# A change to a kernel

A Trainium2 kernel in raw Bass. Each change is traced through the code before it is run; then its result is given, and at the end why.

## The inputs

From the reference program:

~~~python
kernel_name = 'mk_gnn_preln_d4_gnn_r8_b4bd47'
~~~

The reference program's inputs, by name, type and shape:

~~~text
x: float32 [12500, 64]
src: int32 [200000]
dst: int32 [200000]
edge_attr_32: float32 [200000, 32]
edge_type_9: int32 [200000]
L0_gnn_weights: float32 [3, 18, 64, 64]
L0_gnn_biases: float32 [3, 18, 64]
L1_gnn_W: float32 [768, 64]
L1_gnn_b: float32 [64]
L1_gnn_gamma: float32 [64]
L1_gnn_beta: float32 [64]
L3_gnn_We: float32 [64, 32]
L3_gnn_be: float32 [64]
L3_gnn_W1: float32 [64, 64]
L3_gnn_b1: float32 [64]
L3_gnn_W2: float32 [64, 64]
L3_gnn_b2: float32 [64]
~~~

## The kernel

This version passes the check below. Parts that the changes do not touch are left out, as marked.

~~~python
import concourse.bass as bass
from concourse import mybir
from contextlib import ExitStack
FP32 = mybir.dt.float32
BF16 = mybir.dt.bfloat16
FP16 = mybir.dt.float16
I32 = mybir.dt.int32
ALU = mybir.AluOpType
ACT = mybir.ActivationFunctionType
AX = mybir.AxisListType
P = 128
NODES, F, EDGES, EDGE_F, REL = 12500, 64, 200000, 32, 9
NT = -(-NODES // P)
NPAD = NT * P
LAST = NPAD - 1
TILES = 1568
EPAD = TILES * P
BODY = 16
GRP = 4
PAR = BODY // GRP
ITERS = TILES // BODY
KEYS = NT * REL
KH = KEYS // 2
LANE = 1 << 11
# ... lines 25 to 32 left out
PAD_KEY = 3e38
MID = 6271.5
CH = 7
NCH = NT // CH
REL8 = REL - 1
# ... lines 38 to 44 stand in the diff
def at(i, g):
    return i + g // PAR, g % PAR
def pipeline(eng, *stages):
    depth = len(stages) - 1
    def body(i, first=False, last=False):
# ... lines 50 to 57 left out
    body(0, first=True)
# ... lines 59 to 67 left out
def build(nc, x3, srcL, dstL, dstprev, typeL, attrT, w0, w1, b1r, gam, bet,
          weT, g1T, g1b, g2T, out):
    ctx = ExitStack()
    with ctx:
# ... lines 72 to 74 left out
        def unique(name):
            names[name] = names.get(name, 0) + 1
            return f"{name}_{names[name]}"
        def sem(name):
            return ctx.enter_context(nc.semaphore(name))
        def sems(name, n):
            return [sem(f"{name}{i}") for i in range(n)]
        bank = [ctx.enter_context(nc.psum_tensor(f"bank{i}", [P, 512], FP32)) for i in range(8)]
        htab = [nc.dram_tensor(f"htab{i}", [NPAD, F], FP32).ap() for i in range(3)]
# ... lines 84 to 86 left out
        dst_blocks, src_blocks = (nc.dram_tensor(f"{o}_blocks", [N_BLK, ROW], FP32).ap() for o in ("dst", "src"))
        XF = sb("X", [P, NT * F])
        X = XF[:, :].rearrange("p (a f) -> p a f", f=F)
        HY = sb("HY", [P, 2 * NT * F])
        H = HY[:, 0:NT * F].rearrange("p (a f) -> p a f", f=F)
        Y = HY[:, NT * F:2 * NT * F].rearrange("p (a f) -> p a f", f=F)
        Z = sb("Z", [P, NT * F])
        SQ = Z[:, 0:NT * F].rearrange("p (a f) -> p a f", f=F)
        by_dst, by_src = (
            {"row": sb(f"row_{o}", [P, TILES + BODY], I32), "gate": sb(f"gate_{o}", [P, TILES], BF16),
             "same": sb(f"same_{o}", [P, 1]), "chain": sb(f"chain_{o}", [P, 1]),
             "first_end": sb(f"first_end_{o}", [P, 1], I32)} for o in ("dst", "src"))
        gate_max = sb("gate_max", [P, TILES], BF16)
        same_max, chain_max = sb("same_max", [P, 1]), sb("chain_max", [P, 1])
        lane_base = sb("lane_base", [P, 1])
        lane_sign = sb("lane_sign", [P, 2 * 7])
        ident = sb("ident", [P, P])
        ident_b = sb("ident_b", [P, P], BF16)
        ones = sb("ones", [P, P])
# ... lines 106 to 110 left out
        eps_c = sb("eps_c", [P, 1])
        zero_c = sb("zero_c", [P, 1])
        C = sb("C", [P, NT, 2 * REL])
        col = {n: sb("col_" + n, [P, NT]) for n in
               ("cnt", "deg", "rcnt", "has", "neghas", "rdeg", "amp", "att", "t0", "t1", "mean", "rstd",
                "has_out")}
        end_i = sb("end_i", [P, NT + 2 * CH], I32)
        out_end_i = sb("out_end_i", [P, NT + 2 * CH], I32)
        key_buf = [Z[:, k * LANE:k * LANE + LANE] for k in range(2)]
# ... lines 120 to 140 left out
        with ExitStack() as st:
            def tmp(name, shape, dt=FP32):
                return st.enter_context(nc.sbuf_tensor(unique(name), shape, dt))
# ... lines 144 to 155 left out
            with nc.Block() as block:
                @block.sync
                def _(sp):
                    sp.dma_start(src_i, srcL).then_inc(ldi, 16)
                    sp.dma_start(dst_i, dstL).then_inc(ldi, 16)
                    sp.dma_start(type_i, typeL).then_inc(ldi, 16)
                    sp.dma_start(dstprev_i[:, :], dstprev).then_inc(ldi, 16)
# ... lines 163 to 165 left out
                    def step(ins):
                        ins.then_inc(cst, 1)
                        n[0] += 1
                        pool.wait_ge(cst, n[0])
# ... lines 170 to 198 left out
                def _(dve):
                    n = [0]
                    def step(ins):
                        ins.then_inc(prep, 1)
                        n[0] += 1
# ... lines 204 to 235 left out
                    seen()
# ... lines 237 to 245 stand in the diff
            run = sem("run")
            srt, swap_asked, swapped = sem("so_step"), sem("so_ask"), sem("so_swapped")
            heads_hot, weighed, blk_pe, blocks_out, blocks_found = (
                sem("heads_hot"), sem("weighed"), sem("blk_pe"), sem("blocks_out"), sem("blocks_found"))
            dst_in, dst_kept, dst_read, dst_done = sem("dst_in"), sem("dst_kept"), sem("dst_read"), sem("dst_done")
            blk_in, blk_read, pre_kept, keys_in = (
                sems("blk_in", 2), sem("blk_read"), sem("pre_kept"), sem("keys_in"))
# ... lines 253 to 292 left out
            last = tmp("last", [P, 1], I32)
# ... lines 294 to 300 stand in the diff
                def step(ins):
                    ins.then_inc(srt, 1)
                    n[0] += 1
                def seen():
                    dve.wait_ge(srt, n[0])
                def halves(t, w):
                    v = t.rearrange("p (m u w) -> p m u w", u=2, w=w)
                    return v[:, :, 0, :], v[:, :, 1, :]
                def exchange(outs, ins):
                    seen()
                    step(dve.tensor_tensor(outs[0], ins[0], ins[1], ALU.min))
                    step(dve.tensor_tensor(outs[1], ins[0], ins[1], ALU.max))
                    at[0] ^= 1
                def distance(w):
                    a = at[0]
                    exchange(halves(key_buf[1 - a], w), halves(key_buf[a], w))
                def pairs():
# ... lines 318 to 328 stand in the diff
                    step(dve.tensor_tensor(dst[:, :, 0], lo, hi[:, :, ::-1, :], ALU.min))
                    step(dve.tensor_tensor(dst[:, :, 1], lo[:, :, ::-1, :], hi, ALU.max))
                    at[0] ^= 1
                def flip(k):
                    a = at[0]
                    seen()
                    step(dve.tensor_scalar(key_buf[1 - a], key_buf[a], sign[k], None, ALU.mult))
                    at[0] ^= 1
# ... lines 337 to 341 left out
                def quadrants(bit):
# ... lines 343 to 348 left out
                    step(dve.scalar_tensor_tensor(key_buf[a], key_buf[1 - a], -1.0, key_buf[a], ALU.mult,
                                                  ALU.min))
                def within_lane():
# ... lines 352 to 365 stand in the diff
                step(dve.tensor_tensor(dst[:, 0::2], src[:, 0::2], src[:, 1::2][:, ::-1], ALU.min))
                step(dve.tensor_tensor(dst[:, 1::2], src[:, 0::2][:, ::-1], src[:, 1::2], ALU.max))
# ... lines 368 to 407 left out
            def wide(c, h):
                return col[c][:, h].unsqueeze(2).broadcast_to([P, NT // 2, F])
            def center(dve, step, k):
                h = halves_of_nodes[k]
                step(dve.tensor_reduce(col["t0"][:, h], X[:, h, :], AX.X, ALU.add))
                step(dve.tensor_scalar(col["mean"][:, h], col["t0"][:, h], 1.0 / F, None, ALU.mult))
                step(dve.tensor_tensor(H[:, h, :], X[:, h, :], wide("mean", h), ALU.subtract))
            def spread(dve, step, k):
                dve.wait_ge(ln_a, k + 1)
                step(dve.tensor_reduce(col["t0"][:, halves_of_nodes[k]], SQ[:, halves_of_nodes[k], :], AX.X, ALU.add))
# ... lines 418 to 421 left out
                step(dve.scalar_tensor_tensor(H[:, h, :], H[:, h, :], 0.0, wide("rstd", h), ALU.max, ALU.mult))
# ... lines 423 to 469 left out
                    def step(ins):
                        ins.then_inc(run, 1)
                        n[0] += 1
                        return n[0]
# ... lines 474 to 727 left out
            def tmp(name, shape, dt=FP32):
                return st.enter_context(nc.sbuf_tensor(unique(name), shape, dt))
# ... lines 730 to 736 left out
                    def step(ins):
                        ins.then_inc(nd, 1)
                        nn[0] += 1
                        dve.wait_ge(nd, nn[0])
# ... lines 741 to 767 left out
                    step(dve.tensor_scalar(ta[:, :], col["t0"][:, :], 1e-12, None, ALU.max))
# ... lines 769 to 787 left out
                def _(act):
                    act.wait_ge(nd, 6)
                    act.activation(col["t0"][:, :], col["deg"][:, :], ACT.Ln, bias=1.0).then_inc(nd_act, 1)
# ... lines 791 to 800 left out
        def norm(i, table):
# ... lines 802 to 804 left out
            def wide(c, h):
                return col[c][:, h].unsqueeze(2).broadcast_to([P, NT // 2, F])
            with nc.Block() as block:
                @block.vector
                def _(dve):
                    def step(ins):
                        ins.then_inc(v, 1)
                        n[0] += 1
                        dve.wait_ge(v, n[0])
                    for h in parts:
                        step(dve.tensor_reduce(col["t0"][:, h], X[:, h, :], AX.X, ALU.add))
                        step(dve.tensor_scalar(col["mean"][:, h], col["t0"][:, h], 1.0 / F, None, ALU.mult))
                        step(dve.tensor_tensor(H[:, h, :], X[:, h, :], wide("mean", h), ALU.subtract))
                    for k, h in enumerate(parts):
                        dve.wait_ge(a, a0 + k + 1)
                        step(dve.tensor_reduce(col["t0"][:, h], SQ[:, h, :], AX.X, ALU.add))
                    for k, h in enumerate(parts):
                        dve.wait_ge(a, a0 + k + 3)
# ... lines 823 to 830 stand in the diff
                        act.wait_ge(v, v0 + 3 * k + 3)
                        act.activation(SQ[:, h, :], H[:, h, :], ACT.Square).then_inc(a, 1)
                    for k, h in enumerate(parts):
                        act.wait_ge(v, v0 + 7 + k)
                        act.activation(col["t1"][:, h], col["t0"][:, h], ACT.Sqrt, bias=eps_c[:, :],
                                       scale=1.0 / F).then_inc(a, 1)
# ... lines 837 to 845 left out
        def relational():
# ... lines 847 to 851 left out
            with ExitStack() as st:
                def tmp(name, shape, dt=FP32):
                    return st.enter_context(nc.sbuf_tensor(unique(name), shape, dt))
# ... lines 855 to 877 left out
                with nc.Block() as block:
# ... lines 879 to 955 left out
                    def _(dve):
# ... lines 957 to 1002 left out
                            both(i * 2 + 2, 0)
# ... lines 1004 to 1013 stand in the diff
# ... lines 1014 to 1016 left out
                parts = 2 if with_max else 1
                with nc.Block() as block:
                    @block.tensor
                    def _(pe):
                        for q in range(parts):
                            pe.transpose(bank[0][0:sums, q * P:q * P + P], last[:, q * P:q * P + sums], ident[:, :])
                        for q, gate in enumerate((order["chain"], chain_max)[:parts]):
                            mm = pe.matmul(bank[1][:, q * P:q * P + P], gate[:, :].broadcast_to([P, P]), ident[:, :],
# ... lines 1025 to 1051 stand in the diff
                    @block.gpsimd
                    def _(pool):
# ... lines 1054 to 1117 stand in the diff
                        pipeline(dve, runs)
                    @block.sync
                    def _(sp):
                        def store(i, g):
                            n, b = i * PAR + g, g % 2
                            sp.wait_ge(sum_done, n * GRP + GRP + 1)
# ... lines 1124 to 1128 left out
                        for b in range(2):
                            sp.wait_ge(sent[b], ITERS * PAR // 2 * 16)
                carry_over(r1, 4 * F, Wo[:, 1, GRP - 1, :], by_dst, with_max=True)
        def pna_nodes(table):
            RING = 4
            wl, fetched = sem("pn_wl"), sems("pn_fetched", RING)
            mean_done, ms_done, var_done, std_done = (
# ... lines 1136 to 1156 stand in the diff
                R = tmp("R", [P, RING, CH, 4 * F])
# ... lines 1158 to 1160 left out
                bias = tmp("bias", [P, F])
# ... lines 1162 to 1168 stand in the diff
                var = tmp("var", [P, F])
                fac = tmp("fac", [P, F])
                fac2 = tmp("fac2", [P, F])
# ... lines 1172 to 1179 stand in the diff
                        sp.dma_start(W[:, :, :], w1).then_inc(wl, 16)
                        sp.dma_start(bias[:, :], b1r).then_inc(wl, 16)
                        sp.dma_start(gamma[:, :], gam).then_inc(wl, 16)
                        sp.dma_start(beta[:, :], bet).then_inc(wl, 16)
# ... lines 1184 to 1190 stand in the diff
                    def _(pool):
                        for c in range(NCH):
                            wait(pool, t_done, (c - RING + 1) * CH)
                            for k in range(CH):
                                m = c * CH + k
# ... lines 1196 to 1201 stand in the diff
                        def step(ins):
                            ins.then_inc(bn, 1)
                            n[0] += 1
                            dve.wait_ge(bn, n[0])
                        def means(c):
                            q = c % RING
                            dve.wait_ge(fetched[q], (c // RING + 1) * (CH * 16))
                            dve.tensor_tensor(R[:, q, :, 0:P], R[:, q, :, 0:P],
                                              col["rdeg"][:, nodes(c)].unsqueeze(2).broadcast_to([P, CH, P]), ALU.mult
                                              ).then_inc(mean_done, 1)
# ... lines 1212 to 1218 left out
                        def linear(m, first, end):
# ... lines 1220 to 1232 left out
                            if first <= k < end:
                                dve.wait_ge(y_2, k + 1)
# ... lines 1235 to 1240 stand in the diff
                                                   ALU.add))
                            dve.wait_ge(bn_pe, 1)
                            step(dve.tensor_scalar(mu[:, :], bank[4][:, 0:F], -1.0 / SHIFT_OF, None, ALU.mult))
                            step(dve.tensor_tensor(bias[:, :], bias[:, :], mu[:, :], ALU.add))
                            dve.tensor_tensor(Y[:, nodes(0), :], Y[:, nodes(0), :],
# ... lines 1246 to 1251 stand in the diff
                        means(0)
                        variance(0)
                        for m in range(CH + 2):
# ... lines 1255 to 1279 stand in the diff
                        step(dve.reciprocal(fac2[:, :], fac[:, :]))
                        step(dve.tensor_tensor(fac2[:, :], fac2[:, :], gamma[:, :], ALU.mult))
# ... lines 1282 to 1311 stand in the diff
                        pe.wait_ge(wl, 4 * 16)
                        pe.wait_ge(signed, 1)
                        def transpose(m):
# ... lines 1315 to 1317 left out
                            wait(pe, aT_done, m - 1)
# ... lines 1319 to 1321 left out
                        def product(m):
                            pe.wait_ge(aT_done, m + 1)
                            wait(pe, y_read, m - 3)
                            for h in range(2):
# ... lines 1326 to 1361 stand in the diff
                            act.wait_ge(mean_done, c + 1)
                            wait(act, var_done, (c - 1) * 2)
                            act.activation(ms[:, c % 2, :, :], R[:, c % RING, :, 0:F], ACT.Square).then_inc(ms_done, 1)
# ... lines 1365 to 1373 left out
                        def y_squares(c):
# ... lines 1375 to 1377 left out
                            if c == NCH - 1:
                                act.wait_ge(bn, 4)
                            act.activation(SQ[:, nodes(c), :], Y[:, nodes(c), :], ACT.Square).then_inc(squared, 1)
                        squares(0)
                        roots(0)
                        for m in range(NT):
                            evacuate(m)
# ... lines 1385 to 1417 stand in the diff
            with ExitStack() as st:
                def tmp(name, shape, dt=FP32):
                    return st.enter_context(nc.sbuf_tensor(unique(name), shape, dt))
                win = tmp("win", [P, PAR, GRP], I32)
                G = tmp("G", [P, PAR, GRP, F])
# ... lines 1423 to 1473 left out
            def nodes(c):
                return slice(c * CH, c * CH + CH)
            def per_node(name, c):
                return col[name][:, nodes(c)].unsqueeze(2).broadcast_to([P, CH, F])
            with ExitStack() as st:
                def tmp(name, shape, dt=FP32):
                    return st.enter_context(nc.sbuf_tensor(unique(name), shape, dt))
# ... lines 1481 to 1503 left out
                            dve.tensor_reduce(col["t0"][:, nodes(c)], X[:, nodes(c), :], AX.X, ALU.add
                                              ).then_inc(summed, 1)
                            dve.wait_ge(summed, c + 1)
                            dve.tensor_scalar(col["mean"][:, nodes(c)], col["t0"][:, nodes(c)], 1.0 / F, None, ALU.mult
                                              ).then_inc(means, 1)
                            dve.wait_ge(means, c + 1)
                            dve.tensor_tensor(H[:, nodes(c), :], X[:, nodes(c), :], per_node("mean", c), ALU.subtract
                                              ).then_inc(centered, 1)
                            dve.wait_ge(dev_sq, c + 1)
                            dve.tensor_reduce(col["t0"][:, nodes(c)], SQ[:, nodes(c), :], AX.X, ALU.add
                                              ).then_inc(spread_sq, 1)
# ... lines 1515 to 1517 left out
                            dve.scalar_tensor_tensor(H[:, nodes(c), :], H[:, nodes(c), :], 0.0, per_node("rstd", c),
                                                     ALU.max, ALU.mult).then_inc(normed, 1)
# ... lines 1520 to 1528 left out
                    def _(sp):
                        tv = table.rearrange("(p a) f -> p a f", p=P)
                        for c in range(NCH):
                            sp.wait_ge(normed, c + 1)
                            sp.dma_start(tv[:, nodes(c), :], H[:, nodes(c), :]).then_inc(table_in, 16)
                        sp.wait_ge(table_in, NCH * 16)
# ... lines 1535 to 1540 left out
                def tmp(name, shape, dt=FP32):
                    return st.enter_context(nc.sbuf_tensor(unique(name), shape, dt))
# ... lines 1543 to 1575 left out
                    def _(act):
                        def message(i, g):
                            n, b = i * PAR + g, g % 2
                            act.wait_ge(x_done, n + 1)
                            act.activation(D[:, b, :, :], D[:, b, :, :], ACT.Relu).then_inc(d_done, 1)
                        pipeline(act, message)
# ... lines 1582 to 1635 left out
                def tmp(name, shape, dt=FP32):
                    return st.enter_context(nc.sbuf_tensor(unique(name), shape, dt))
# ... lines 1638 to 1647 left out
                    def _(sp):
                        for t, d in ((W1, g1T), (W2, g2T), (b1, g1b)):
                            sp.dma_start(t[:, :], d).then_inc(wl, 16)
                    @block.gpsimd
                    def _(pool):
                        fetch(pool, r3, win, R, win_ready, fetched)
# ... lines 1654 to 1742 left out
            def _(sp):
                sp.dma_start(out, X[:, :, :]).then_inc(stored, 16)
                sp.wait_ge(stored, 16)
# ... lines 1746 to 1753 left out
    dst = np.asarray(dst)
    dst_flat = np.concatenate([dst, np.full(EPAD - EDGES, LAST, dst.dtype)])
    before = np.concatenate([np.full(1, -1, dst.dtype), dst_flat[TILES - 1:-1:TILES]])
# ... lines 1757 to 1761 left out
    def rows(v):
        return np.broadcast_to(np.asarray(v).reshape(1, F), (P, F))
# ... lines 1764 to 1782 left out
~~~

## The check

Each version is built for the chip and then run in the instruction-level simulator with its race detector on. The run must end, and the outputs must be finite and agree with the reference within bounds. A version can fail by a data race, a semaphore race, a deadlock, NaN or inf, wrong values, a read of memory that it has not written, or a refusal by the build. The simulator fills memory that was never written with NaN and refuses most reads of bytes that still belong to an earlier tile.

## Change 1, to the kernel above

~~~diff
--- before.py
+++ after.py
@@ -38,7 +38,7 @@
 AVG_D_LOG = 2.833
 EPS = 1e-5
 BIG = 1e30
-BN_STEPS = 14
+BN_STEPS = 13
 def wait(eng, s, value):
     if not (isinstance(value, int) and value <= 0):
         eng.wait_ge(s, value)
@@ -237,9 +237,14 @@
                     step(dve.tensor_scalar(lane_sign[:, 0:7], bits_i[:, :], -2.0, 1.0, ALU.mult, ALU.add))
                     seen()
                     step(dve.tensor_tensor(lane_sign[:, 8:14], lane_sign[:, 0:6], lane_sign[:, 1:7], ALU.mult))
-                    step(dve.tensor_copy(key_buf[0][:, 0:TILES], key_f))
-                    for t in key_buf:
-                        step(dve.memset(t[:, TILES:LANE], PAD_KEY))
+                    first = key_buf[0].rearrange("p (j t) -> p j t", t=2)
+                    sign = lane_sign[:, 0:1]
+                    half = LANE // 2
+                    step(dve.tensor_scalar(first[:, :, 0], key_f[:, 0:half], sign, None, ALU.mult))
+                    step(dve.tensor_scalar(first[:, 0:TILES - half, 1], key_f[:, half:TILES], sign, None, ALU.mult))
+                    step(dve.tensor_scalar(first[:, TILES - half:half, 1],
+                                           zero_c[:, 0:1].broadcast_to([P, LANE - TILES]), PAD_KEY, sign,
+                                           ALU.add, ALU.mult))
                     split(src_i, ia, ib)
                     step(dve.scalar_tensor_tensor(by_dst["row"][:, 0:TILES], ia, float(NT), ib, ALU.mult, ALU.add))
                     step(dve.tensor_copy(ident_b[:, :], ident[:, :]))
@@ -294,7 +299,7 @@
             last_id = tmp("last_id", [P, 1], I32)
             heads_copied = (24, 53)
             sign = {n: lane_sign[:, n:n + 1] for n in range(14)}
-            swaps, final = ((1, 5), (0, 6), (1, 5)), 0
+            swaps, final = ((0, 5), (1, 6), (0, 5)), 1
             halves_of_nodes = (slice(0, NT // 2), slice(NT // 2, NT))
             def sort_keys(dve):
                 n, at, swap_no = [0], [0], [0]
@@ -318,11 +323,9 @@
                     a = at[0]
                     exchange((key_buf[1 - a][:, 0::2], key_buf[1 - a][:, 1::2]),
                              (key_buf[a][:, 0::2], key_buf[a][:, 1::2]))
-                def filled(t, w):
-                    return t[:, 0:-(-TILES // w) * w]
                 def mirrored(k):
                     a = at[0]
-                    src, dst = (filled(key_buf[q], 4 * k).rearrange("p (m u j t) -> p m u j t", u=2, j=k, t=2)
+                    src, dst = (key_buf[q].rearrange("p (m u j t) -> p m u j t", u=2, j=k, t=2)
                                 for q in (a, 1 - a))
                     lo, hi = src[:, :, 0], src[:, :, 1]
                     seen()
@@ -352,14 +355,10 @@
                     pairs()
                     for b in range(9, -1, -1):
                         distance(2 << b)
-                def filled_distance(w):
-                    a = at[0]
-                    exchange(halves(filled(key_buf[1 - a], 2 * w), w), halves(filled(key_buf[a], 2 * w), w))
                 for b in range(10):
                     mirrored(1 << b)
                     for d in range(b - 1, -1, -1):
-                        filled_distance(2 << d)
-                flip(0)
+                        distance(2 << d)
                 a = at[0]
                 src, dst = key_buf[a], key_buf[1 - a]
                 seen()
@@ -823,8 +822,6 @@
                         step(dve.reciprocal(col["rstd"][:, h], col["t1"][:, h]))
                         step(dve.scalar_tensor_tensor(H[:, h, :], H[:, h, :], 0.0, wide("rstd", h), ALU.max,
                                                       ALU.mult))
-                    for h in parts:
-                        step(dve.tensor_tensor(X[:, h, :], X[:, h, :], H[:, h, :], ALU.add))
                 @block.scalar
                 def _(act):
                     for k, h in enumerate(parts):
@@ -1004,10 +1001,13 @@
                         both(NT // 2 - 2, 1)
                         both(NT // 2 - 1, 0, last=True)
                         add_mean(NT // 2 - 1, 0)
+        CARRY = ("up", "rows", "joined", "run", "down", "fixed", "put")
+        carried = {s: sem(f"co_{s}") for s in CARRY}
+        carry_counts = {s: 0 for s in CARRY}
         def carry_over(table, width, last, order, with_max=False):
             sums = min(width, P)
-            up, rows_in, joined, run, down, fixed, put = (
-                sem(unique(f"co_{s}")) for s in ("up", "rows", "joined", "run", "down", "fixed", "put"))
+            up, rows_in, joined, run, down, fixed, put = (carried[s] for s in CARRY)
+            before = dict(carry_counts)
             with ExitStack() as st:
                 def tmp(name, shape, dt=FP32):
                     return st.enter_context(nc.sbuf_tensor(unique(name), shape, dt))
@@ -1025,27 +1025,27 @@
                                            start=True, stop=True)
                         mm.then_inc(up, 1)
                         for q in range(parts):
-                            pe.wait_ge(run, q + 2)
+                            pe.wait_ge(run, before["run"] + q + 2)
                             pe.transpose(bank[2 + q][:, 0:sums], total[0:sums, q, 0:P], ident[0:sums, 0:sums]
                                          ).then_inc(down, 1)
                     @block.scalar
                     def _(act):
-                        act.wait_ge(up, 1)
+                        act.wait_ge(up, before["up"] + 1)
                         act.activation(lasts[0:sums, 0:parts * P], bank[0][0:sums, 0:parts * P], ACT.Copy
                                        ).then_inc(joined, 1)
                     @block.vector
                     def _(dve):
                         dve.memset(total[:, :, 0:1], 0.0).then_inc(run, 1)
-                        dve.wait_ge(joined, 1)
+                        dve.wait_ge(joined, before["joined"] + 1)
                         for q, (op0, op1) in enumerate(((ALU.mult, ALU.add), (ALU.add, ALU.max))[:parts]):
-                            dve.wait_ge(run, q + 1)
+                            dve.wait_ge(run, before["run"] + q + 1)
                             dve.tensor_tensor_scan(total[0:sums, q, 1:P + 1], bank[1][0:sums, q * P:q * P + P],
                                                    lasts[0:sums, q * P:q * P + P], 0.0 if q == 0 else -BIG, op0, op1
                                                    ).then_inc(run, 1)
-                        dve.wait_ge(rows_in, 16)
+                        dve.wait_ge(rows_in, before["rows"] + 16)
                         for q, (gate, op0, op1) in enumerate(((order["same"], ALU.mult, ALU.add),
                                                               (same_max, ALU.add, ALU.max))[:parts]):
-                            dve.wait_ge(down, q + 1)
+                            dve.wait_ge(down, before["down"] + q + 1)
                             a = ends[:, q * P:q * P + sums]
                             dve.scalar_tensor_tensor(a, bank[2 + q][:, 0:sums], gate[:, :], a, op0, op1
                                                      ).then_inc(fixed, 1)
@@ -1054,64 +1054,89 @@
                         at = bass.IndirectOffsetOnAxis(order["first_end"][:, 0:1], 0)
                         pool.indirect_dma_start(ends[:, :], None, table, at, bounds_check=EPAD - 1, oob_is_err=True
                                                 ).then_inc(rows_in, 16)
-                        pool.wait_ge(fixed, parts)
+                        pool.wait_ge(fixed, before["fixed"] + parts)
                         pool.indirect_dma_start(table, at, ends[:, :], None, bounds_check=EPAD - 1, oob_is_err=True
                                                 ).then_inc(put, 16)
-                        pool.wait_ge(put, 16)
+                        pool.wait_ge(put, before["put"] + 16)
+            for name, more in (("up", 1), ("rows", 16), ("joined", 1), ("run", 1 + parts), ("down", parts),
+                               ("fixed", parts), ("put", 16)):
+                carry_counts[name] += more
         def pna_edges():
             win_ready, gathered = sem("pe_win_ready"), sems("pe_gathered", PAR)
-            parts_done, sum_done, max_done = sem("pe_parts"), sem("pe_sum"), sem("pe_max")
+            squares_in, signed_in, negative = sem("pe_squares"), sem("pe_signed"), sem("pe_negative")
+            sum_done, max_done = sem("pe_sum"), sem("pe_max")
             sent = sems("pe_sent", 2)
             with ExitStack() as st:
                 def tmp(name, shape, dt=FP32):
                     return st.enter_context(nc.sbuf_tensor(unique(name), shape, dt))
                 win = tmp("win", [P, PAR, GRP], I32)
-                G = tmp("G", [P, PAR, GRP, 3 * F])
+                G = tmp("G", [P, PAR, GRP, F])
+                minus = tmp("minus", [P, P])
                 Wo = tmp("Wo", [P, 2, GRP, 4 * F])
                 out_v = r1.rearrange("(p t) f -> p t f", p=P)
+                def parts(g, h):
+                    return bank[2 * g + h][:, 0:6 * F].rearrange("p (s k f) -> p s k f", s=3, k=2)
                 with nc.Block() as block:
                     @block.gpsimd
                     def _(pool):
                         def gather(i, g):
                             n = i * PAR + g
                             pool.wait_ge(win_ready, n + 1)
-                            wait(pool, max_done, (n - PAR) * GRP + GRP)
+                            wait(pool, signed_in, n - PAR + 1)
+                            wait(pool, squares_in, n - PAR + 1)
                             pool.sem_inc(pool_passed, 1)
                             for k in range(GRP):
                                 pool.indirect_dma_start(
-                                    G[:, g, k, F:2 * F], None, htab[0],
+                                    G[:, g, k, :], None, htab[0],
                                     bass.IndirectOffsetOnAxis(win[:, g, k:k + 1], 0)).then_inc(gathered[g], 16)
                         pipeline(pool, gather)
+                    @block.tensor
+                    def _(pe):
+                        pe.wait_ge(negative, 1)
+                        def signed(i, g):
+                            n = i * PAR + g
+                            pe.wait_ge(gathered[g], i * (GRP * 16) + GRP * 16)
+                            wait(pe, max_done, (n - PAR) * GRP + GRP)
+                            for h in range(2):
+                                x = G[:, g, 2 * h:2 * h + 2, :].rearrange("p k f -> p (k f)")
+                                pe.matmul(bank[2 * g + h][:, 0:2 * F], minus[:, :], x, start=True, stop=True)
+                                mm = pe.matmul(bank[2 * g + h][:, 2 * F:4 * F], ident[:, :], x, start=True, stop=True)
+                            mm.then_inc(signed_in, 1)
+                        pipeline(pe, signed)
                     @block.scalar
                     def _(act):
-                        def parts(i, g):
-                            act.wait_ge(gathered[g], i * (GRP * 16) + GRP * 16)
-                            act.activation(G[:, g, :, 2 * F:3 * F], G[:, g, :, F:2 * F], ACT.Square
-                                           ).then_inc(parts_done, 1)
-                            act.activation(G[:, g, :, 0:F], G[:, g, :, F:2 * F], ACT.Copy, scale=-1.0
-                                           ).then_inc(parts_done, 1)
-                        pipeline(act, parts)
+                        def squares(i, g):
+                            n = i * PAR + g
+                            act.wait_ge(signed_in, n + 1)
+                            for h in range(2):
+                                sq = act.activation(parts(g, h)[:, 2], G[:, g, 2 * h:2 * h + 2, :], ACT.Square)
+                            sq.then_inc(squares_in, 1)
+                        pipeline(act, squares)
                     @block.vector
                     def _(dve):
+                        dve.tensor_scalar(minus[:, :], ident[:, :], -1.0, None, ALU.mult).then_inc(negative, 1)
                         dve.memset(Wo[:, 1, GRP - 1, :], 0.0).then_inc(sum_done, 1)
+                        def halves(v):
+                            return v.rearrange("p (s f) -> p s f", s=2)
                         def sources(n, g):
                             dve.tensor_copy(win[:, g, :], by_dst["row"][:, bass.ds(n * GRP, GRP)]
                                             ).then_inc(win_ready, 1)
                         def runs(i, g):
                             n, b = i * PAR + g, g % 2
-                            dve.wait_ge(parts_done, n * 2 + 2)
+                            dve.wait_ge(signed_in, n + 1)
+                            dve.wait_ge(squares_in, n + 1)
                             wait(dve, sent[b], (i * 2 + g // 2) * 16)
                             sources(n + PAR, g)
                             for k in range(GRP):
                                 before = Wo[:, b, k - 1, :] if k else Wo[:, 1 - b, GRP - 1, :]
-                                t = bass.ds(n * GRP + k, 1)
+                                t, of_k = bass.ds(n * GRP + k, 1), parts(g, k // 2)[:, :, k % 2, :]
                                 dve.wait_ge(sum_done, n * GRP + k + 1)
-                                dve.scalar_tensor_tensor(Wo[:, b, k, 0:2 * F], before[:, 0:2 * F],
-                                                         by_dst["gate"][:, t], G[:, g, k, F:3 * F], ALU.mult, ALU.add
+                                dve.scalar_tensor_tensor(halves(Wo[:, b, k, 0:2 * F]), halves(before[:, 0:2 * F]),
+                                                         by_dst["gate"][:, t], of_k[:, 1:3], ALU.mult, ALU.add
                                                          ).then_inc(sum_done, 1)
                                 wait(dve, max_done, n * GRP + k)
-                                dve.scalar_tensor_tensor(Wo[:, b, k, 2 * F:4 * F], before[:, 2 * F:4 * F],
-                                                         gate_max[:, t], G[:, g, k, 0:2 * F], ALU.add, ALU.max
+                                dve.scalar_tensor_tensor(halves(Wo[:, b, k, 2 * F:4 * F]), halves(before[:, 2 * F:4 * F]),
+                                                         gate_max[:, t], of_k[:, 0:2], ALU.add, ALU.max
                                                          ).then_inc(max_done, 1)
                         for g in range(PAR):
                             sources(g, g)
@@ -1136,21 +1161,19 @@
                 sem("pn_mean"), sem("pn_ms"), sem("pn_var"), sem("pn_std"))
             t_done, aT_done, y_done = sem("pn_t"), sem("pn_aT"), sem("pn_y")
             y_1, y_2, y_read = sem("pn_y1"), sem("pn_y2"), sem("pn_yread")
-            signed, moved, summed, squared = (
-                sem(f"pn_{s}") for s in ("signed", "moved", "summed", "squared"))
-            bn, bn_pe, bn_act = sem("pn_bn"), sem("pn_bn_pe"), sem("pn_bn_act")
-            x_new, means_in, spreads, rooted, turned, centered, normed, normed_act, table_in = (
-                sem(f"pn_{s}") for s in ("x_new", "means_in", "spreads", "rooted", "turned", "centered", "normed", "normed_act",
-                                         "table"))
+            residual, signed, moved, summed, squared, summed_sq = (
+                sem(f"pn_{s}") for s in ("residual", "signed", "moved", "summed", "squared", "summed_sq"))
+            bn, bn_pe, bn_act, scaled = sem("pn_bn"), sem("pn_bn_pe"), sem("pn_bn_act"), sem("pn_scaled")
+            x_new, centered, dev_sq, spread_sq, rooted, normed, table_in = (
+                sem(f"pn_{s}") for s in ("x_new", "centered", "dev_sq", "spread_sq", "rooted", "normed", "table"))
             y_bank = (2, 3, 6, 7)
             WIDE = 2 * CH
             WIDES = NT // WIDE
-            BY_ACT = 8
             SHIFT_OF = CH * P
             def nodes(c):
                 return slice(c * CH, c * CH + CH)
-            def wide(k, first=0):
-                return slice(k * WIDE + first, k * WIDE + WIDE)
+            def wide(k):
+                return slice(k * WIDE, k * WIDE + WIDE)
             with ExitStack() as st:
                 def tmp(name, shape, dt=FP32):
                     return st.enter_context(nc.sbuf_tensor(unique(name), shape, dt))
@@ -1162,7 +1185,7 @@
                 gamma = tmp("gamma", [P, F])
                 beta = tmp("beta", [P, F])
                 accs = tmp("accs", [P, 3, F])
-                junk = tmp("junk", [P, 2, F])
+                S = tmp("S", [P, 2, CH, F])
                 acc = tmp("acc", [P, 2, F])
                 mu = tmp("mu", [P, F])
                 mu_sq = tmp("mu_sq", [P, F])
@@ -1172,8 +1195,8 @@
                 off = tmp("off", [P, F])
                 def wide_nodes(t):
                     return t[:, :].unsqueeze(1).broadcast_to([P, WIDE, F])
-                def per_node(name, k, first):
-                    return col[name][:, wide(k, first)].unsqueeze(2).broadcast_to([P, WIDE - first, F])
+                def per_node(name, k):
+                    return col[name][:, wide(k)].unsqueeze(2).broadcast_to([P, WIDE, F])
                 with nc.Block() as block:
                     @block.sync
                     def _(sp):
@@ -1184,7 +1207,6 @@
                         tv = table.rearrange("(p a) f -> p a f", p=P)
                         for k in range(WIDES):
                             sp.wait_ge(normed, k + 1)
-                            sp.wait_ge(normed_act, k + 1)
                             sp.dma_start(tv[:, wide(k), :], H[:, wide(k), :]).then_inc(table_in, 16)
                         sp.wait_ge(table_in, WIDES * 16)
                     @block.gpsimd
@@ -1196,6 +1218,14 @@
                                 pool.indirect_dma_start(R[:, c % RING, k, :], None, r1,
                                                         bass.IndirectOffsetOnAxis(end_i[:, m:m + 1], 0)
                                                         ).then_inc(fetched[c % RING], 16)
+                        pool.tensor_tensor(X[:, :, :], X[:, :, :], H[:, :, :], ALU.add).then_inc(residual, 1)
+                        pool.wait_ge(bn, BN_STEPS)
+                        for k in range(1, WIDES):
+                            pool.tensor_tensor(Y[:, wide(k), :], Y[:, wide(k), :], wide_nodes(fac2), ALU.mult
+                                               ).then_inc(scaled, 1)
+                            pool.wait_ge(scaled, 2 * k - 1)
+                            pool.tensor_tensor(Y[:, wide(k), :], Y[:, wide(k), :], wide_nodes(off), ALU.add
+                                               ).then_inc(scaled, 1)
                     @block.vector
                     def _(dve):
                         n = [0]
@@ -1235,6 +1265,16 @@
                                 dve.scalar_tensor_tensor(Y[:, k, :], bank[y_bank[k % 4]][:, 0:F],
                                                          col["has"][:, k:k + 1], accs[:, k % 3, :], ALU.mult, ALU.add
                                                          ).then_inc(y_read, 1)
+                        def add_up(c):
+                            dve.wait_ge(y_read, c * CH + CH)
+                            wait(dve, summed, c)
+                            dve.tensor_tensor(S[:, 0, :, :], S[:, 0, :, :], Y[:, nodes(c), :], ALU.add
+                                              ).then_inc(summed, 1)
+                        def add_up_squares(c):
+                            dve.wait_ge(squared, c + 1)
+                            wait(dve, summed_sq, c)
+                            dve.tensor_tensor(S[:, 1, :, :], S[:, 1, :, :], SQ[:, nodes(c), :], ALU.add
+                                              ).then_inc(summed_sq, 1)
                         def shift_all():
                             dve.wait_ge(y_read, CH)
                             step(dve.tensor_reduce(acc[:, 0, :], Y[:, nodes(0), :].rearrange("p a f -> p f a"), AX.X,
@@ -1246,6 +1286,7 @@
                                               mu[:, :].unsqueeze(1).broadcast_to([P, CH, F]), ALU.add
                                               ).then_inc(moved, 1)
                             dve.wait_ge(moved, 1)
+                        dve.memset(S[:, :, :, :], 0.0)
                         dve.wait_ge(wl, 4 * 16)
                         dve.tensor_scalar(W[0:F, 1, :], W[0:F, 1, :], -1.0, None, ALU.mult).then_inc(signed, 1)
                         dve.wait_ge(signed, 1)
@@ -1255,25 +1296,31 @@
                             linear(m, 0, CH)
                             if m == 3:
                                 means(1)
-                            elif m == 5:
                                 variance(1)
                         shift_all()
                         for m in range(CH, NT + 2):
                             linear(m, CH, NT)
-                            c = m // CH + 1
-                            if m % CH == 3 and c < NCH:
-                                means(c)
-                            elif m % CH == 5 and c < NCH:
-                                variance(c)
+                            c = m // CH
+                            if m % CH == 2 and c <= NCH - 1:
+                                add_up(c - 1)
+                            elif m % CH == 3 and c + 1 < NCH:
+                                means(c + 1)
+                            elif m % CH == 4 and c + 1 < NCH:
+                                variance(c + 1)
+                            elif m % CH == 6 and c <= NCH - 1:
+                                add_up_squares(c - 1)
                         dve.wait_ge(y_read, NT)
                         step(dve.tensor_scalar(Y[:, NT - 1, :], Y[:, NT - 1, :], real[:, :], None, ALU.mult))
-                        for q in range(2):
-                            dve.wait_ge(summed, 2 * NCH - 1 + q)
-                            step(dve.tensor_reduce(acc[:, q, :], bank[4 + q][:, 0:CH * F].rearrange("p (a f) -> p f a", f=F),
-                                                   AX.X, ALU.add))
-                        step(dve.tensor_scalar(mu[:, :], acc[:, 0, :], 1.0 / NODES, None, ALU.mult))
+                        add_up(NCH - 1)
+                        add_up_squares(NCH - 1)
+                        dve.wait_ge(summed, NCH)
+                        dve.wait_ge(summed_sq, NCH)
+                        step(dve.tensor_reduce(acc[:, :, :], S[:, :, :, :].rearrange("p s a f -> p s f a"), AX.X,
+                                               ALU.add))
+                        dve.wait_ge(bn_pe, 2)
+                        step(dve.tensor_scalar(mu[:, :], bank[5][:, 0:F], 1.0 / NODES, None, ALU.mult))
                         step(dve.tensor_tensor(mu_sq[:, :], mu[:, :], mu[:, :], ALU.mult))
-                        step(dve.scalar_tensor_tensor(var[:, :], acc[:, 1, :], 1.0 / NODES, mu_sq[:, :], ALU.mult,
+                        step(dve.scalar_tensor_tensor(var[:, :], bank[5][:, F:2 * F], 1.0 / NODES, mu_sq[:, :], ALU.mult,
                                                       ALU.subtract))
                         step(dve.tensor_scalar(var[:, :], var[:, :], 0.0, None, ALU.max))
                         dve.wait_ge(bn_act, 1)
@@ -1282,30 +1329,34 @@
                         step(dve.scalar_tensor_tensor(mu_sq[:, :], mu[:, :], -1.0, fac2[:, :], ALU.mult, ALU.mult))
                         step(dve.tensor_tensor(off[:, :], mu_sq[:, :], beta[:, :], ALU.add))
                         assert n[0] == BN_STEPS, n[0]
-                        def new_x(k):
-                            step(dve.tensor_tensor(Y[:, wide(k), :], Y[:, wide(k), :], wide_nodes(fac2), ALU.mult))
-                            step(dve.tensor_tensor(Y[:, wide(k), :], Y[:, wide(k), :], wide_nodes(off), ALU.add))
+                        step(dve.tensor_tensor(Y[:, wide(0), :], Y[:, wide(0), :], wide_nodes(fac2), ALU.mult))
+                        step(dve.tensor_tensor(Y[:, wide(0), :], Y[:, wide(0), :], wide_nodes(off), ALU.add))
+                        def front(k):
+                            wait(dve, scaled, 2 * k)
                             dve.scalar_tensor_tensor(X[:, wide(k), :], Y[:, wide(k), :], 0.0, X[:, wide(k), :], ALU.max,
                                                      ALU.add).then_inc(x_new, 1)
                             dve.wait_ge(x_new, k + 1)
                             step(dve.tensor_reduce(col["t0"][:, wide(k)], X[:, wide(k), :], AX.X, ALU.add))
-                            dve.tensor_scalar(col["mean"][:, wide(k)], col["t0"][:, wide(k)], 1.0 / F, None, ALU.mult
-                                              ).then_inc(means_in, 1)
+                            step(dve.tensor_scalar(col["mean"][:, wide(k)], col["t0"][:, wide(k)], 1.0 / F, None, ALU.mult))
+                            dve.tensor_tensor(H[:, wide(k), :], X[:, wide(k), :], per_node("mean", k), ALU.subtract
+                                              ).then_inc(centered, 1)
+                        def spread(k):
+                            dve.wait_ge(dev_sq, k + 1)
+                            dve.tensor_reduce(col["t0"][:, wide(k)], SQ[:, wide(k), :], AX.X, ALU.add
+                                              ).then_inc(spread_sq, 1)
                         def scale(k):
-                            dve.wait_ge(means_in, k + 1)
-                            dve.tensor_tensor(H[:, wide(k, BY_ACT), :], X[:, wide(k, BY_ACT), :],
-                                              per_node("mean", k, BY_ACT), ALU.subtract).then_inc(centered, 1)
                             dve.wait_ge(rooted, k + 1)
                             step(dve.reciprocal(col["rstd"][:, wide(k)], col["t1"][:, wide(k)]))
-                            dve.scalar_tensor_tensor(col["t0"][:, wide(k)], col["mean"][:, wide(k)], -1.0,
-                                                     col["rstd"][:, wide(k)], ALU.mult, ALU.mult).then_inc(turned, 1)
                             dve.wait_ge(centered, k + 1)
-                            dve.scalar_tensor_tensor(H[:, wide(k, BY_ACT), :], H[:, wide(k, BY_ACT), :], 0.0,
-                                                     per_node("rstd", k, BY_ACT), ALU.max, ALU.mult).then_inc(normed, 1)
-                        new_x(0)
+                            dve.scalar_tensor_tensor(H[:, wide(k), :], H[:, wide(k), :], 0.0, per_node("rstd", k),
+                                                     ALU.max, ALU.mult).then_inc(normed, 1)
+                        dve.wait_ge(residual, 1)
+                        front(0)
                         for k in range(1, WIDES):
-                            new_x(k)
+                            spread(k - 1)
+                            front(k)
                             scale(k - 1)
+                        spread(WIDES - 1)
                         scale(WIDES - 1)
                     @block.tensor
                     def _(pe):
@@ -1326,36 +1377,18 @@
                                 mm = pe.matmul(bank[y_bank[m % 4]][:, 0:3 * F], aT[:, m % 2, h, :], W[:, h, :],
                                                start=h == 0, stop=h == 1)
                             mm.then_inc(y_done, 1)
-                        def add_up(c):
-                            pe.wait_ge(y_read, c * CH + CH)
-                            if c == 0:
-                                pe.wait_ge(moved, 1)
-                            if c == NCH - 1:
-                                pe.wait_ge(bn, 4)
-                            pe.matmul(bank[4][:, 0:CH * F], ones[:, :], Y[:, nodes(c), :].rearrange("p a f -> p (a f)"),
-                                      start=c == 0, stop=c == NCH - 1).then_inc(summed, 1)
-                        def add_up_squares(c):
-                            pe.wait_ge(squared, c + 1)
-                            pe.matmul(bank[5][:, 0:CH * F], ones[:, :], SQ[:, nodes(c), :].rearrange("p a f -> p (a f)"),
-                                      start=c == 0, stop=c == NCH - 1).then_inc(summed, 1)
                         transpose(0)
                         for m in range(NT):
-                            c = m // CH
-                            if (m + 1) % CH:
+                            if m + 1 < NT:
                                 transpose(m + 1)
                             product(m)
                             if m == CH - 1:
                                 pe.wait_ge(bn, 1)
                                 pe.matmul(bank[4][:, 0:F], ones[:, :], acc[:, 0, :], start=True, stop=True
                                           ).then_inc(bn_pe, 1)
-                            if (m + 1) % CH == 0 and m + 1 < NT:
-                                transpose(m + 1)
-                            if m % CH == 3 and c:
-                                add_up(c - 1)
-                            elif m % CH == 5 and c:
-                                add_up_squares(c - 1)
-                        add_up(NCH - 1)
-                        add_up_squares(NCH - 1)
+                        pe.wait_ge(bn, 5)
+                        pe.matmul(bank[5][:, 0:2 * F], ones[:, :], acc[:, :, :].rearrange("p s f -> p (s f)"), start=True,
+                                  stop=True).then_inc(bn_pe, 1)
                     @block.scalar
                     def _(act):
                         def squares(c):
@@ -1385,33 +1418,18 @@
                             c = m // CH
                             if m % CH == 3 and c:
                                 y_squares(c - 1)
-                            if m % CH == 5 and c + 1 < NCH:
+                            if m % CH == 4 and c + 1 < NCH:
                                 squares(c + 1)
-                            elif m % CH == 6 and c + 1 < NCH:
                                 roots(c + 1)
                         y_squares(NCH - 1)
-                        act.wait_ge(bn, 10)
+                        act.wait_ge(bn, 9)
                         act.activation(fac[:, :], var[:, :], ACT.Sqrt, bias=eps_c[:, :]).then_inc(bn_act, 1)
-                        def spread(k):
-                            act.wait_ge(means_in, k + 1)
-                            for a in range(k * WIDE, k * WIDE + WIDE):
-                                wait(act, spreads, a - 1)
-                                act.activation(junk[:, a % 2, :], X[:, a, :], ACT.Square, bias=col["mean"][:, a:a + 1],
-                                               scale=-1.0, accum_out=col["t1"][:, a:a + 1]).then_inc(spreads, 1)
-                            act.wait_ge(spreads, k * WIDE + WIDE)
-                            act.activation(col["t1"][:, wide(k)], col["t1"][:, wide(k)], ACT.Sqrt, bias=eps_c[:, :],
+                        for k in range(WIDES):
+                            act.wait_ge(centered, k + 1)
+                            act.activation(SQ[:, wide(k), :], H[:, wide(k), :], ACT.Square).then_inc(dev_sq, 1)
+                            act.wait_ge(spread_sq, k + 1)
+                            act.activation(col["t1"][:, wide(k)], col["t0"][:, wide(k)], ACT.Sqrt, bias=eps_c[:, :],
                                            scale=1.0 / F).then_inc(rooted, 1)
-                        def rows(k):
-                            act.wait_ge(turned, k + 1)
-                            for a in range(k * WIDE, k * WIDE + BY_ACT):
-                                last = act.activation(H[:, a, :], X[:, a, :], ACT.Relu, bias=col["t0"][:, a:a + 1],
-                                                      scale=col["rstd"][:, a:a + 1])
-                            last.then_inc(normed_act, 1)
-                        spread(0)
-                        for k in range(1, WIDES):
-                            spread(k)
-                            rows(k - 1)
-                        rows(WIDES - 1)
         def sum_edges():
             win_ready, gathered, sum_done, sent = (
                 sem("se_win"), sems("se_gathered", PAR), sem("se_sum"), sems("se_sent", 2))
~~~

### Trace

1. Hunks in order.
- `BN_STEPS` 14 to 13.
- Prep: `key_buf[0]` is filled through view `first`, sign applied, pads signed, and `key_buf[1]` gets no pad.
- Sort: `swaps` and `final` flip index, `filled` and `filled_distance` go, `flip(0)` goes.
- `norm`: `X += H` goes.
- `carry_over`: seven semaphores shared between calls, thresholds offset by `before`.
- `pna_edges`: `G` shrinks, `minus` is new, PE writes -x and x into banks 0..7, ACT writes squares there, DVE reads PSUM.
- `pna_nodes`: `S` replaces PE accumulation in banks 4 and 5, Pool does the residual and Y scaling, the normalisation returns to centre, square, spread and root.

2. Prep fill. `half` = 1024. Slots: t=0 takes keys 0..1023; t=1 takes keys 1024..1567 in 544 places and 480 pads (`LANE - TILES` = 480). All 2048 words are written. `sign` is `lane_sign[:, 0:1]`, written by the step before the printed `seen()`, so it is ordered. Three steps replace three steps, so later `prep` counts stand. `zero_c` is a new read; the lines that write it and any wait on them are left out, so no fault can be claimed there.

3. Does sorting still work without `flip(0)`? `mirrored` and `distance(2 << d)` sort the t=0 and t=1 lists separately. The old code negated the sorted lists before the even/odd merge; now the values are negated before sorting. Both lists reach the merge monotone in the same direction, and `dst[:, 0::2] = min(src even, reversed odd)` splits ascending lists equally well. Pads are ±3e38, finite. The first `mirrored(1)` runs over all 2048 columns and writes all of `key_buf[1]`, so the missing pad there is never read.

4. Parity. One toggle of `at[0]` vanishes ahead of every swap, so indexes 1,0,1 become 0,1,0 and `final` becomes 1. The second members 5,6,5 stay. The last key read is now of Z columns 0..2047, which overlap the first half of SQ (split at 3136) only. The lines that order SQ writes against the last key read are left out; this is an open risk, not a finding.

5. `norm`. Two steps fewer per call; ACT's printed thresholds (`v0 + 3*k + 3`, `v0 + 7 + k`) lie before them. Does anything need X summed before `pna_nodes`? In the printed `pna_edges` and `carry_over`, nothing touches X or H. Where `v0` comes from is left out.

6. `carry_over` counts for parts=2: up 1, rows 16, joined 1, run 1 memset + 2 scans = 3, down 2, fixed 2, put 16. These match the table, and each wait is `before` plus the old value. `before` is a snapshot, so the later update of `carry_counts` cannot alter it. On the second call, with parts=1, the run waits are 3+1 and, for PE, 3+2; both are reachable only by that call's increments.

7. `pna_edges` data. Bank 2g+h, g 0..3, spans 0..7; 6F = 384 fp32 fits 512. Columns 0:128 are -x, 128:256 x, 256:384 squares. `of_k[:, 1:3]` is (x, x²) for the sums and `of_k[:, 0:2]` is (-x, x) for the maxima, as the old G slices held. Does the second `start=True` destroy the first result? The Trainium skill's PSUM page says first_mm clears bits of the bank and not data, and neither matmul accumulates, so -x stays. Each DVE instruction has one PSUM tensor input, and ACT writes fp32. All are legal.

8. `pna_edges` order. For n=0..3, the waits `(n-4)*4+4` and `n-3` are at most 0 and are skipped. n=4: Pool needs `signed_in` ≥ 1 and `squares_in` ≥ 1, so both readers of G[0] are finished. PE needs `max_done` ≥ 4, group 0's last maximum, which follows its sums on DVE's FIFO. ACT waits `signed_in` ≥ n+1 before its bank write; DVE waits both counts before reading. So no two engines hold a bank together. Last n=391: gathered threshold is 97*64+64, matching 98 trips. `win` slot g is rewritten only after `signed_in` ≥ n+1, which implies the gather ended. `minus` is guarded by `negative`.

9. `pna_nodes` step count: shift 1..3, mask 4, reduce 5, mu 6, mu_sq 7, var 8, clamp 9, reciprocal 10, gamma 11, mu_sq 12, off 13. The assert holds; ACT's 9, PE's 5 and Pool's 13 name the right steps. `bn_pe` 1 is the shift, 2 the bank 5 sums.

10. `S`. Is the memset, which has no increment, ordered with `add_up(0)`? It precedes the W negation on DVE, whose `signed` is awaited on the same engine; a strict FIFO engine with a drain between operations has finished the memset by then. `add_up(c)` covers c=0..12 at m%7==2 and 13 at the end: 14 increments, and `summed` ≥ 14 is reached. Squares likewise at m%7==6. Chunk 0 comes after `moved`, chunk 13 after the masked step.

11. Deadlock in the reordered loop? DVE's `variance(1)` at m=3 needs ACT's `squares(1)`, after `evacuate(4)`. PE's `transpose(4)` follows `product(2)`, whose `y_read` wait is -1 and skipped. Middle c=5: `variance(6)` at DVE m=39 needs `evacuate(39)`; PE before that needs `y_read` ≥ 35 for `product(38)`, while DVE's stages reach about node 37. PE's `transpose(7)` now precedes `product(6)`, but roots(1) runs in ACT after `evacuate(4)`, needing only the earlier products. No cycle appears in the printed lines.

12. Pool work. Residual X += H: no printed pna_nodes access to X, nor write to H, precedes `dve.wait_ge(residual, 1)`. Scaling k=1: product gives scaled 1, wait 1, addition gives 2; k=6 ends at 12, and `front(6)` waits 12. Could Pool overwrite Y under ACT's squares or DVE's sums? DVE waited `summed` and `summed_sq` at 14 before bn 5, and Pool waits bn 13. DVE's own scaling touches only `wide(0)`.

13. Tail. DVE does front(0), spread(0), front(1), scale(0) and so on; ACT squares after `centered`, roots after `spread_sq`. `t0` is overwritten by spread only after the mean step, and H is rescaled after `rooted`, which follows ACT's read of H. SP's `normed` covers the whole wide slice. S adds 3072 bytes against junk, while G shrinks elsewhere.

14. Weighing. No printed line yields a fault. The riskiest new access is Pool's in-place scaling of Y, closed by `pool.wait_ge(bn, BN_STEPS)`. The remaining doubt is with left-out lines: `zero_c`'s writer and SQ against the moved final key buffer. The forecast is a pass.

Verdict before the run: it passes the check (chance of passing: 77 in 100).

### Result

The version passed the check. It also gave the right result on a Trainium2 chip.

## Why change 1 passed

A near version failed with a data race:

~~~text
PsumBankConflict: PSUM bank conflict (core 0): PE WRITE(bank0) and the earlier Activation WRITE(bank0) both use PSUM bank 0, partitions 0-31, and nothing orders them: the earlier instruction is Activation instruction #1018 and engine PE is only synchronized with Activation instructions through #1017.
Prior Instruction I-3388 : ACT Activation wait:S[pe_gathered0]>=64 out=[dt.float32@bank0_set+256:[[512, 128], [1, 128]]] in=[dt.float32@G_1_set:[[1024, 128], [1, 128]], 0, 1, 0] func=ActivationFunctionType.Square 
[cut]
~~~

From that version to this one:

~~~diff
--- before.py
+++ after.py
@@ -1108,6 +1108,5 @@
                         def squares(i, g):
                             n = i * PAR + g
-                            act.wait_ge(gathered[g], i * (GRP * 16) + GRP * 16)
-                            wait(act, max_done, (n - PAR) * GRP + GRP)
+                            act.wait_ge(signed_in, n + 1)
                             for h in range(2):
                                 sq = act.activation(parts(g, h)[:, 2], G[:, g, 2 * h:2 * h + 2, :], ACT.Square)
~~~

`squares` makes ACT write the third pair of column blocks of the same banks that `signed` fills from PE, and both engines start from the same gather. Banks 2g and 2g+1 would therefore be written by two engines at once.

The line that keeps this right is `act.wait_ge(signed_in, n + 1)`. `signed_in` rises once per group, on the last matmul of the second bank. The Trainium skill's TensorE page says matmuls complete in program order, so all four matmuls are done when ACT starts. PE's next use of these banks is ordered too: PE waits `max_done`, and DVE's maxima follow its own `squares_in` wait. PE's `max_done` wait also reaches ACT through `signed_in`, so ACT needs no copy of it.

The near version let ACT go on `gathered[g]` and `max_done` only. Its message names PE's write to bank 0 against ACT's Square write at `bank0_set+256`, waiting on `pe_gathered0` at 64, with PE synchronized only through the previous ACT instruction.

The rule is in the message and on the PSUM page: two engines in one bank and quadrant must be ordered, even at disjoint columns.

The trace in hindsight. The forecast was right. Step 8 decided it: PE, ACT and DVE take each bank in turn. It did not single out the `signed_in` wait as the riskiest closing line; step 14 chose Pool's scaling of Y.

Step 10 has false ground in "with a drain between operations has finished the memset by then". The vector-engine page says the DRAIN is not a data-visibility fence; DVE's wait on `signed`, raised by a later DVE instruction, orders the memset. Step 11 is one product too far in "PE before that needs `y_read` ≥ 35 for `product(38)`": the printed loop issues `transpose(39)` before `product(38)`, so the product ahead of it is `product(37)`, whose wait is `y_read` ≥ 34. The slip is on the safe side and leaves the conclusion standing. The counts of steps 9, 10 and 12 recompute correctly.

Steps 2, 4 and 5 leave `zero_c`, the SQ overlap and `v0` to omitted lines. Step 11 rests on omitted `linear` and `evacuate` lines and the rough "about node 37". The pass and the chip result leave no failure from these doubts in the runs made.

To carry over. When a change makes a second engine write into a PSUM bank that PE fills from the same input, check that its wait counts PE's completed matmuls for that group and not only the shared input's arrival, because disjoint columns do not separate the two writes.
